# Per-step score maxima transposed on TensorE through a psA slot, then shipped to the query rows with two DMAs per step instead of eight

A Trainium2 kernel in raw Bass, reviewed for correctness before it was run.

## The reference

~~~python
import numpy as np
import jax
import jax.numpy as jnp
def _softmax(x, axis=-1):
    return jax.nn.softmax(x, axis=axis)
def _gelu(x):
    return jax.nn.gelu(x, approximate=True)
def _silu(x):
    return jax.nn.silu(x)
def _sigmoid(x):
    return jax.nn.sigmoid(x)
def _layernorm(x, axis=-1, eps=1e-05):
    m = jnp.mean(x, axis=axis, keepdims=True)
    v = jnp.var(x, axis=axis, keepdims=True)
    return (x - m) / jnp.sqrt(v + eps)
def _scatter_add(tgt, idx, src, axis=0):
    return tgt.at[idx].add(src)
def _segment_sum(src, seg, n):
    return jax.ops.segment_sum(src, seg, n)
kernel_name = 'mk_prb_d1_jaxref_r4_c800f6'
def setup_inputs(seed: int=0):
    np.random.seed(seed)
    _w = jnp.asarray
    def _L0_attn_setup():
        import jax, jax.numpy as jnp
        import numpy as np
        B, S, D = (2, 512, 256)
        N_HEADS, N_KV_HEADS = (16, 4)
        HEAD_DIM = D // N_HEADS
        KV_GROUPS = N_HEADS // N_KV_HEADS
        ROPE_BASE = 10000.0
        def _apply_rope(t, cos, sin):
            t1, t2 = jnp.split(t, 2, axis=-1)
            return jnp.concatenate([t1 * cos - t2 * sin, t1 * sin + t2 * cos], axis=-1)
        key = jax.random.key(seed)
        ks = jax.random.split(key, 5)
        s = 0.02
        return {'x': jax.random.normal(ks[0], (B, S, D), dtype=jnp.float32), 'wq': jax.random.normal(ks[1], (D, D), dtype=jnp.float32) * s, 'wk': jax.random.normal(ks[2], (D, N_KV_HEADS * HEAD_DIM), dtype=jnp.float32) * s, 'wv': jax.random.normal(ks[3], (D, N_KV_HEADS * HEAD_DIM), dtype=jnp.float32) * s, 'wo': jax.random.normal(ks[4], (D, D), dtype=jnp.float32) * s}
    _L0_attn_in = _L0_attn_setup()
    def _L0_ffn_setup():
        import jax, jax.numpy as jnp
        import numpy as np
        B, N, D = (4, 512, 256)
        SPARSITY = 0.01
        key = jax.random.key(seed)
        k1, k2, k3 = jax.random.split(key, 3)
        x = jax.random.normal(k1, (B, N, D), dtype=jnp.float32)
        spatial = jax.random.normal(k2, (D, D), dtype=jnp.float32) * 0.02
        freq = jnp.fft.fft(spatial, axis=-1)
        k = int(D * SPARSITY)
        mag = jnp.abs(freq)
        kth = jax.lax.top_k(mag, k)[0][:, -1:]
        w_sparse = jnp.where(mag >= kth, freq, 0.0 + 0j)
        bias = jax.random.normal(k3, (D,), dtype=jnp.float32) * 0.01
        return {'x': x, 'w_freq_real': jnp.real(w_sparse).astype(jnp.float32), 'w_freq_imag': jnp.imag(w_sparse).astype(jnp.float32), 'bias': bias}
    _L0_ffn_in = _L0_ffn_setup()
    _d = {'L0_attn_x': _L0_attn_in['x'], 'L0_attn_wq': _L0_attn_in['wq'], 'L0_attn_wk': _L0_attn_in['wk'], 'L0_attn_wv': _L0_attn_in['wv'], 'L0_attn_wo': _L0_attn_in['wo'], 'L0_ffn_w_freq_real': _L0_ffn_in['w_freq_real'], 'L0_ffn_w_freq_imag': _L0_ffn_in['w_freq_imag'], 'L0_ffn_bias': _L0_ffn_in['bias']}
    _x0 = _d['L0_attn_x']
    _d['L0_attn_x'] = jax.random.normal(jax.random.fold_in(jax.random.key(seed), 1), (2, 2048, 256), dtype=_x0.dtype)
    del _x0
    return _d
def reference(L0_attn_x, L0_attn_wq, L0_attn_wk, L0_attn_wv, L0_attn_wo, L0_ffn_w_freq_real, L0_ffn_w_freq_imag, L0_ffn_bias):
    def _L0_attn_ref(x, wq, wk, wv, wo):
        import jax, jax.numpy as jnp
        import numpy as np
        B, S, D = (2, 512, 256)
        N_HEADS, N_KV_HEADS = (16, 4)
        HEAD_DIM = D // N_HEADS
        KV_GROUPS = N_HEADS // N_KV_HEADS
        ROPE_BASE = 10000.0
        def _apply_rope(t, cos, sin):
            t1, t2 = jnp.split(t, 2, axis=-1)
            return jnp.concatenate([t1 * cos - t2 * sin, t1 * sin + t2 * cos], axis=-1)
        Bx, Sx, Dx = x.shape
        q = (x @ wq).reshape(Bx, Sx, N_HEADS, HEAD_DIM)
        k = (x @ wk).reshape(Bx, Sx, N_KV_HEADS, HEAD_DIM)
        v = (x @ wv).reshape(Bx, Sx, N_KV_HEADS, HEAD_DIM)
        half = HEAD_DIM // 2
        inv_freq = 1.0 / ROPE_BASE ** (jnp.arange(0, half, dtype=jnp.float32) / half)
        pos = jnp.arange(Sx, dtype=jnp.float32)
        ang = pos[:, None] * inv_freq[None, :]
        cos = jnp.cos(ang)[:, None, :]
        sin = jnp.sin(ang)[:, None, :]
        q = _apply_rope(q, cos, sin)
        k = _apply_rope(k, cos, sin)
        k = jnp.broadcast_to(k[:, :, None, :, :], (Bx, Sx, KV_GROUPS, N_KV_HEADS, HEAD_DIM)).reshape(Bx, Sx, N_HEADS, HEAD_DIM)
        v = jnp.broadcast_to(v[:, :, None, :, :], (Bx, Sx, KV_GROUPS, N_KV_HEADS, HEAD_DIM)).reshape(Bx, Sx, N_HEADS, HEAD_DIM)
        scale = 1.0 / jnp.sqrt(jnp.float32(HEAD_DIM))
        scores = jnp.einsum('bshd,bthd->bhst', q, k) * scale
        causal = jnp.tril(jnp.ones((Sx, Sx), dtype=bool))
        scores = jnp.where(causal[None, None, :, :], scores, jnp.float32(-jnp.inf))
        attn = jax.nn.softmax(scores, axis=-1)
        out = jnp.einsum('bhst,bthd->bshd', attn, v).reshape(Bx, Sx, Dx)
        return out @ wo
    def _L0_ffn_ref(x, w_freq_real, w_freq_imag, bias):
        import jax, jax.numpy as jnp
        import numpy as np
        B, N, D = (4, 512, 256)
        SPARSITY = 0.01
        w = jax.lax.complex(w_freq_real, w_freq_imag)
        x_freq = jnp.fft.fft(x, axis=-1)
        y_freq = jnp.einsum('bnd,do->bno', x_freq, w)
        y = jnp.real(jnp.fft.ifft(y_freq, axis=-1))
        return y + bias
    x = L0_attn_x
    xn = _layernorm(x, axis=-1)
    x = x + _L0_attn_ref(xn, L0_attn_wq, L0_attn_wk, L0_attn_wv, L0_attn_wo) + _L0_ffn_ref(xn, L0_ffn_w_freq_real, L0_ffn_w_freq_imag, L0_ffn_bias)
    return x
_drawn_inputs = setup_inputs
def setup_inputs(seed=0):
    import zlib
    import numpy as np
    out = dict(_drawn_inputs(seed))
    spreads = {}
    factors = {'L0_attn_wq': 8.0,
     'L0_attn_wk': 8.0,
     'L0_attn_wv': 8.0,
     'L0_attn_wo': 8.0,
     'L0_ffn_bias': 27.383}
    for name, (base, spread) in spreads.items():
        noise = np.random.default_rng([zlib.crc32(name.encode()), seed]).standard_normal(out[name].shape)
        drawn = base * np.exp(spread * noise) if base else spread * noise
        out[name] = jnp.asarray(drawn.astype(out[name].dtype))
    for name, factor in factors.items():
        out[name] = (out[name] * factor).astype(out[name].dtype)
    return out
~~~

## The kernel before

This version passed the check below.

Parts that the change does not touch are left out, as marked.

~~~python
import concourse.bass as bass
from concourse import mybir
from contextlib import ExitStack
def attention_fourier_block(nc, x, wq, wk, wv, wo, w_re, w_im, bias, dft, rope, out):
    fp32 = mybir.dt.float32
    bf16 = mybir.dt.bfloat16
    f32r = mybir.dt.float32r
    ALU = mybir.AluOpType
    ACT = mybir.ActivationFunctionType
    AX = mybir.AxisListType
    P = 128
    NB, SEQ, D = x.shape
    KV = 4
    HD = wk.shape[1] // KV
    NH = D // HD
    R = NH // KV
    N8 = HD // 2
    KD = KV * HD
    KC = D // P
    CH = 512
    CT = CH // P
    NJ = SEQ // CH
    CHUNKS = NB * NJ
    STEPS = CHUNKS * KV
    BTILES = SEQ // P
    ROWS = 3 * HD
    FULL = ROWS + 2
    HALF = 64
    KS = NJ + 1
    RING = 3
    STATS_AT = 1
    BESIDE = [4, 8, 12, 16] + [20, 24, 28, 32] + [36, 40, 44, 48] + [52, 56, 60, 62] + [66, 70, 74, 78] + [82, 86, 90, 94] + [96, 98, 100, 102] + [106] * 4
    STAGE_FIRST = (16, 17, 18, 19, 20)
    LAG = 2
    DEEP = 3
    VW = 32
    NEG = -1.0e30
    WARM = 44
    EPS = 1e-5
    QC0, KC0, VC0 = 0, D, D + P
    WCOLS = D + P + KD
    BY_HALF = (0, 2, 1, 3)
    USES = (4, 4, 2, 2)
    PART_ROWS = (0, 0, 1)
    KEY_ROWS = (0, 1, 0)
    x_v = x.rearrange("b (t p) d -> p (b t) d", p=P)
    out_v = out.rearrange("b (t p) d -> p (b t) d", p=P)
    scratch = nc.dram_tensor("parts_scratch", [CHUNKS, 2, D + KD, CH], fp32, kind="Internal").ap()
# ... lines 49 to 64 left out
    UNITS = [units(n // KV % NJ) for n in range(STEPS)]
    BEGIN = [0]
    for n in range(STEPS):
        BEGIN.append(BEGIN[-1] + len(UNITS[n]))
    TOTAL = BEGIN[STEPS]
# ... lines 70 to 74 left out
    A_USES, LAST_OF = [], []
# ... lines 76 to 78 left out
    OPENING = [("rope", 0, 0), ("rope", 1, 0), ("t", 0, 0), ("t", 0, 1), ("qk", 0), ("qk", 1), ("qk", 2)]
    OPENING += [("rope", m, k) for m in range(2) for k in range(1, NJ)]
    OPENING += [("v", 0), ("t", 1, 0), ("t", 1, 1), ("qk", 3)]
    def schedule():
# ... lines 83 to 93 left out
        aside_at, beside, asked = 0.0, 0, 0
        started, loads, waiting_x, norms = {3}, [], [], set()
        stage = [("qk", 4), ("v", 1), ("qk", 5)]
        stage += [("t", cc, c) if kind == "t" else (("qk", 3 * cc + c) if kind == "qk" else ("v", cc))
                 for cc in range(2, CHUNKS) for kind, c in (("t", 0), ("t", 1), ("qk", 0), ("qk", 1), ("qk", 2), ("v", 0))]
        back = [("e", cc, h) if kind == "e" else (("e2", cc, h) if kind == "e2" else ("e3", cc, h, i))
                for cc in range(CHUNKS) for h in range(2) for kind, i in (("e", 0), ("e2", 0), ("e3", 0), ("e3", 1))]
        normed = {}
        on_at = {}
        pooled = {}
        big = 1.0e9
        def add_pool(ready, rank, job):
            nonlocal asked
            asked += 1
            pool_jobs.append((ready, rank, asked, job))
        def run_pool(until):
            nonlocal pool_free
            while pool_jobs:
                at = max(pool_free, min(e[0] for e in pool_jobs))
                if at > until:
                    return
# ... lines 115 to 126 left out
                elif job[0] == "r":
# ... lines 128 to 135 left out
                    else:
                        parts_at[m] = pool_free
                        if m + 1 in qc_at and m + 1 not in started:
                            started.add(m + 1)
                            add_pool(max(pool_free, qc_at[m + 1]), 1.0, ("r", m + 1, 0))
                        issue_dma(pool_free, ("store", m))
                elif job[0] == "add":
                    _, cc, h, i = job
                    adds[cc, h, i] = pool_free
                    if i == 1:
                        issue_dma(pool_free, ("out", cc, h))
        def issue_dma(ready, job):
            nonlocal sp_free, dma_free
            start = max(sp_free, ready + 0.1)
            count = {"shift": 8, "store": 4, "kload": 6, "qload": 6, "out": 1, "x": 1}[job[0]]
            size = {"shift": 0.01, "store": 0.5, "kload": 0.8, "qload": 1.5, "out": 0.25, "x": 0.5}[job[0]]
            sp_free = start + count * (0.62 if job[0] in ("shift", "store") else 0.45)
            dma.append(job)
            if job[0] == "shift":
                shifted[job[1]] = sp_free + 2.3
                return
            dma_free = max(dma_free, start + 0.5) + size / 0.2
            landed = max(dma_free, sp_free) + 2.0
            if job[0] == "store":
                stored[job[1]] = landed
                m = job[1]
# ... lines 162 to 164 left out
            elif job[0] == "out":
                outs[job[1], job[2]] = landed
                if job[2] == 1 and job[1] + NJ < CHUNKS:
                    waiting_x.append((landed, job[1] + NJ))
            elif job[0] == "x":
                x_at[job[1]] = landed
            elif job[0] == "qload":
                q_ready[job[1]] = landed
        def run_dma():
# ... lines 174 to 191 left out
            for cc in range(2, CHUNKS):
                if cc not in norms and cc - 1 in xnT_at and cc in x_at and x_at[cc] <= now:
                    norms.add(cc)
                    add_pool(max(xnT_at[cc - 1], x_at[cc]), 1.5, ("n", cc))
        def full(kind, took, ready):
            nonlocal now, mode
            start = max(now, half[0], half[1], ready) + (0.15 if mode == "half" else 0.0)
            half[0] = half[1] = start + took
            now, mode = start + took - 0.1, kind
            return start + took + 0.12
        def rows(h, took, ready):
            nonlocal now, mode
            start = max(now, half[h], ready)
# ... lines 205 to 209 left out
            return start + took + 0.12
        def on_act(end, took, ready=0.0):
            nonlocal act
            act = max(act, end + 0.07, ready) + took
            return act
        def on_dve(end, took):
            nonlocal dve
            dve = max(dve, end + 0.07) + took
            return dve
        def bank_ready():
            return ring[len(ring) - RING] if len(ring) >= RING else 0.0
        def slot_ready():
            return slots[len(slots) - 2] if len(slots) >= 2 else 0.0
        def take(job, done):
# ... lines 224 to 271 left out
        def back_ready():
# ... lines 273 to 280 left out
            return max(on_at.get((cc, h), big), bank_ready())
        def do_b():
            nonlocal next_b
            g, k = next_b
# ... lines 285 to 298 left out
        def do_a():
# ... lines 300 to 304 left out
            per = len(heads) // 2
            end = rows(a_part, per * max(0.19, w * 0.00046) + (0.08 if diag else 0.0), a_ready())
            pe.append(("a", len(slots), a_part))
            if a_part == 1:
                a_part = 0
                return
            a_part = 1
            next_a += 1
            seq_a.append(use)
            slots.append(on_dve(end, 0.154 + 0.001042 * 2 * per * w) + 0.1)
            if use == LAST_OF[n]:
                dve += 0.95
                issue_dma(dve, ("shift", n))
                if n == STATS_AT:
                    dve += 6.5
        def do_v():
            nonlocal next_v
            g = next_v
            n, u = where(g)
            w = CH - UNITS[n][u][1]
            end = full("values", 2 * max(0.1, w * 0.00088), v_ready())
            pe.append(("pv", g))
            pv_at.append(end)
            next_v += 1
            if u == len(UNITS[n]) - 1:
                copied.append(on_act(end, 0.53))
        def do_stage():
            job = stage.pop(0)
            took = {"t": 0.45, "qk": 1.75, "v": 1.0}[job[0]]
# ... lines 334 to 349 left out
            else:
                take(job, on_act(end, 0.32))
        def do_back():
            job = back[0]
            ready = back_ready()
# ... lines 355 to 376 left out
        while next_v < TOTAL or back:
            run_pool(now)
            run_dma()
            ready = {"a": a_ready(), "b": b_ready(), "v": v_ready(), "s": stage_ready(), "e": back_ready()}
            soon = now + 0.05
            choice = None
            step = min(where(min(next_b[0], TOTAL - 1))[0], STEPS - 1)
            first_s = step in STAGE_FIRST and ready["s"] <= soon
            aside = "s" if first_s else ("e" if ready["e"] <= soon else ("s" if ready["s"] <= soon else None))
            if aside and beside >= BESIDE[step] and min(ready["a"], ready["b"], ready["v"]) < big:
                aside = None
            if a_part == 0:
                choice = "a" if not (ready["b"] <= soon and pe[-1][0] != "b") else "b"
            elif aside and pe and pe[-1][0] == "pv" and now - aside_at > 2.5 and act - now > 0.5:
                choice = aside
            elif ready["a"] <= soon and dve - now < 1.4:
                choice = "a"
            elif ready["b"] <= soon and act - now < 1.2:
                choice = "b"
            elif ready["v"] <= soon:
                choice = "v"
            elif aside:
                choice = aside
            elif ready["a"] <= soon:
                choice = "a"
            elif ready["b"] <= soon:
                choice = "b"
            else:
                first = min(ready.values())
                assert first < big, (ready, next_b, next_v, next_a, stage[:1], back[:1])
                choice = min(("a", "b", "v"), key=lambda k: ready[k])
                if ready[choice] > first + 1.0 and (beside < BESIDE[step] or ready[choice] == big):
                    choice = min(ready, key=lambda k: ready[k])
            if choice in ("s", "e"):
                aside_at = now
                beside += 1
            {"a": do_a, "b": do_b, "v": do_v, "s": do_stage, "e": do_back}[choice]()
        now += 1000.0
        run_pool(now)
        return pe, pool, dma, bank, seq_a
    PE_ORDER, POOL_ORDER, DMA_ORDER, BANK, SEQ_A = schedule()
    for k, job in enumerate(OPENING):
        BANK[job] = k
    LAST_USE = [SEQ_A.index(use) for use in LAST_OF]
    ROOTS_JOB = ("b", BEGIN[STATS_AT + 2], 0)
    ROOTS_BACK = next(job[1] for job in PE_ORDER[PE_ORDER.index(ROOTS_JOB):] if job[0] == "a") + 2
    ACT_ORDER, waiting = [], []
    for job in PE_ORDER:
        if job[0] == "pv":
            n, u = where(job[1])
            if u == 0:
                ACT_ORDER += waiting
                waiting = []
            if u == len(UNITS[n]) - 1:
                waiting.append(("sums", n))
        elif job[0] == "e":
            ACT_ORDER += waiting
            waiting = []
        elif job[0] != "a":
            ACT_ORDER.append(job)
            if job[0] == "b":
                ACT_ORDER += waiting
                waiting = []
    ACT_ORDER += waiting
    def back_job(e):
        return SEQ_A.index(("e", e // 2, e % 2))
    def last_bank(g):
        n, u = where(g)
        return BANK["s", g, UNITS[n][u][2] - 1]
    def diag_of(g):
        n, u = where(g)
        return UNITS[n][u][3]
    ctx = ExitStack()
    with ctx:
        def sb(name, shape, dt):
            return ctx.enter_context(nc.sbuf_tensor(name, shape, dt))
        def pb(name, shape, dt):
            return ctx.enter_context(nc.psum_tensor(name, shape, dt))
        def sem(name):
            return ctx.enter_context(nc.semaphore(name))
# ... lines 457 to 492 left out
        stat = sb("stat", [P, CHUNKS * CT, 2], fp32)
        var = sb("var", [P, CHUNKS * CT], fp32)
        std = sb("std", [P, CHUNKS * CT], fp32)
        rstd = sb("rstd", [P, CHUNKS * CT], fp32)
        tmp = sb("tmp", [P, CHUNKS * CT], fp32)
        tmp2 = sb("tmp2", [P, CHUNKS * CT], fp32)
        pmax = sb("pmax", [P, R, CT, NJ], fp32)
        smax = sb("smax", [P, R * CT], fp32)
        spart = sb("spart", [P, 2, 2, R * CT // 2], f32r)
        spartT = sb("spartT", [P, 2, 2 * R * CT], fp32)
        rl = sb("rl", [P, 2, NH], fp32)
        psA = pb("psA", [P, 4, 512], fp32)
        psS = pb("psS", [P, RING, 512], fp32)
        psO = pb("psO", [P, 512], fp32)
        S = {name: sem(name) for name in (
            "wqk_in", "wv_in", "rope_in", "rest_in", "dft_in", "bias_in", "wo_in", "x_two_in",
            "ident_ready", "const_ready", "ones_ready", "rep_ready", "rest_ready", "negated", "w_ready", "dft_first", "t_copied", "dft_second", "m_copied",
            "bn_ready", "stat_ready", "var_ready", "std_ready", "newton",
            "xn_first", "xn_ready", "bias_added",
            "first_turn", "first_sum", "first_parts", "turn_done", "parts_done", "stored_0", "stored_1",
            "q_first_in", "q_in_0", "q_in_1", "k_in_0", "k_in_1",
            "bank_full", "bank_free", "a_full", "a_free", "pv_done", "o_copied", "diag_masked",
            "smax_ready", "spart_ready", "spartT_ready", "shift_in_0", "shift_in_1",
            "rl_ready", "o_normed", "out_ready", "out_stored")}
        x_in = [sem(f"x_in{c}") for c in range(NJ)]
        stored = (S["stored_0"], S["stored_1"])
        q_in = (S["q_in_0"], S["q_in_1"])
        k_in = (S["k_in_0"], S["k_in_1"])
        shift_in = (S["shift_in_0"], S["shift_in_1"])
        def tile_of(m, t):
            return rep_first[:, m, t] if t < CT else (rep_cos, rep_sin)[m][:, t - CT]
        def slot_of(cc):
# ... lines 525 to 531 left out
        FIRST = (0, 1, 2)
# ... lines 533 to 540 left out
        def _(sp):
            def store(m):
                if m in FIRST:
                    sp.wait_ge(S["first_parts"], 2 * FIRST.index(m) + 2)
                else:
                    sp.wait_ge(S["parts_done"], 2 * turned_by_pool(m) + 2)
# ... lines 547 to 549 left out
                for half in range(2):
                    for part in range(2):
                        rows = scratch[cc, part, at:at + w * HD, :].rearrange("(h m n) s -> m h n s", m=2, n=N8)
                        sp.dma_start(rows[half], parts[half * HALF:half * HALF + w * N8, m % 2, part, :].bitcast(fp32)).then_inc(stored[m % 2], 16)
            def load_k(cc):
                sp.wait_ge(stored[3 * cc % 2], 16 * (stores_before(3 * cc) + 4))
# ... lines 556 to 571 left out
            def load_first_q(t, rest):
                m = 1 + t
                sp.wait_ge(stored[m % 2], 16 * (stores_before(m) + 4))
                steps = slice(1, KV) if rest else slice(0, 1)
                at = slice(t * P + 2 * HD, (t + 1) * P) if rest else slice(t * P, t * P + 2 * HD)
                for row, part in enumerate(PART_ROWS):
                    sp.dma_start(q_st[t * HALF + row * HD:t * HALF + (row + 1) * HD, steps, :, :].rearrange("d g r s -> d (g r) s").bitcast(fp32),
                                 scratch[0, part, at, :].rearrange("(h d) s -> d h s", d=HD)).then_inc(q_in[0] if rest else S["q_first_in"], 16)
            def load_shift(n):
                sp.wait_ge(S["spartT_ready"], n + 1)
                for t in range(2):
                    rows = q_st[t * HALF + ROWS:t * HALF + FULL, n % (2 * KV), :, :].bitcast(fp32)
                    rows = rows.rearrange("o r (i k s) -> o (r i) k s", i=CT, k=CT)
                    for k in range(CT):
                        sp.dma_start(rows[:, :, k, :], spartT[32 * k + 16 * t:32 * k + 16 * (t + 1), n % 2, :]).then_inc(shift_in[n % 2], 16)
            def store_out(cc, h):
                sp.wait_ge(S["out_ready"], CT * cc + 2 * h + 2)
                sp.dma_start(out_v[:, CT * cc + 2 * h:CT * cc + 2 * h + 2, :], x_sb[:, xt(cc, 2 * h):xt(cc, 2 * h) + 2, :]).then_inc(S["out_stored"], 16)
            for m in range(2):
                sp.dma_start(rope_sb[:, m, 0:CT, :], rope[m, 0:CH, :].rearrange("(t p) n -> p t n", p=P)).then_inc(S["rope_in"], 16)
            for i in range(CT):
                sp.dma_start(x_sb[:, i:i + 1, :], x_v[:, i:i + 1, :]).then_inc(x_in[0], 16)
            sp.dma_start(wq_raw, wq.rearrange("(c p) n -> p c n", p=P)).then_inc(S["wqk_in"], 16)
            sp.dma_start(wk_raw, wk.rearrange("(c p) n -> p c n", p=P)).then_inc(S["wqk_in"], 16)
# ... lines 596 to 631 left out
        def _(pool):
            def half(t):
                return slice(t * HALF, (t + 1) * HALF)
            def ones_rows(slot, t):
                nc.gpsimd.memset(k_st[t * HALF + 32:(t + 1) * HALF, slot, :, :].bitcast(fp32), -1.0).then_inc(S["ones_ready"], 1)
                pool.wait_ge(S["ones_ready"], 2 * slot + t + 1)
            nc.gpsimd.memset(ident[:, :], 0.0).then_inc(S["ident_ready"], 1)
            pool.wait_ge(S["ident_ready"], 1)
            nc.gpsimd.affine_select(out=ident[:, :], in_=ident[:, :], compare_op=ALU.not_equal, fill=1.0, base=0,
# ... lines 641 to 647 left out
            for t in range(2):
# ... lines 649 to 653 left out
                for h in range(2):
                    nc.gpsimd.affine_select(out=mask_r[half(t), h, :], in_=mask_r[half(t), h, :], compare_op=ALU.is_ge, fill=NEG, base=0,
                                            pattern=[[-1, HALF]], channel_multiplier=1).then_inc(S["const_ready"], 1)
                pool.wait_ge(S["const_ready"], made + 4)
                nc.gpsimd.affine_select(out=mask_l[half(t), 1, 0:HALF], in_=mask_l[half(t), 1, 0:HALF], compare_op=ALU.not_equal, fill=1.0, base=-(HALF - 1),
                                        pattern=[[0, HALF]], channel_multiplier=1).then_inc(S["const_ready"], 1)
                nc.gpsimd.affine_select(out=mask_r[half(t), 1, :], in_=mask_r[half(t), 1, :], compare_op=ALU.not_equal, fill=NEG, base=-(HALF - 1),
                                        pattern=[[0, HALF]], channel_multiplier=1).then_inc(S["const_ready"], 1)
                pool.wait_ge(S["const_ready"], made + 6)
            def normalise(cc):
# ... lines 664 to 679 left out
            def rotate(m, s):
# ... lines 681 to 687 left out
                elif s == 1:
                    pool.wait_ge(S["turn_done"], base + 1)
                    nc.gpsimd.tensor_tensor(turn[0:HALF, 1, :], qc[HALF:P, m % 2, :], sin_sb[HALF:P, span], ALU.mult).then_inc(S["turn_done"], 1)
                    pool.wait_ge(S["turn_done"], base + 2)
                elif s == 2:
                    pool.wait_ge(S["turn_done"], base + 2)
                    nc.gpsimd.tensor_tensor(turn[HALF:P, 1, :], qc[0:HALF, m % 2, :], sin_sb[0:HALF, span], ALU.mult).then_inc(S["turn_done"], 1)
                    pool.wait_ge(S["turn_done"], base + 3)
                elif s == 3:
# ... lines 697 to 705 left out
            def add_out(cc, h, i):
                pool.wait_ge(S["bank_free"], BANK["e3", cc, h, i] + 1)
                pool.wait_ge(S["bias_added"], cc + 1)
                rows = x_sb[:, xt(cc, 2 * h + i), :]
                nc.gpsimd.tensor_tensor(rows, rows, e3_sb[:, i, :], ALU.add).then_inc(S["out_ready"], 1)
            def mask_diag(g):
                n, u = where(g)
# ... lines 713 to 762 left out
        def _(act):
            def tables(m, k):
# ... lines 765 to 769 left out
                else:
# ... lines 771 to 774 left out
                    else:
                        nc.scalar.activation(rest[0:HALF], bank[0:HALF], ACT.Copy)
                        nc.scalar.activation(rest[HALF:P], bank[HALF:P], ACT.Copy, scale=-1.0).then_inc(S["bank_free"], 1)
            def copy_xnT(cc, c):
                act.wait_ge(S["bank_full"], BANK["t", cc, c] + 1)
# ... lines 780 to 782 left out
            def copy_qk(m):
                act.wait_ge(S["bank_full"], BANK["qk", m] + 1)
                if m - 2 in FIRST:
                    act.wait_ge(S["first_turn"], 3 * FIRST.index(m - 2) + 3)
                elif m >= 2:
                    act.wait_ge(S["turn_done"], 4 * turned_by_pool(m - 2) + 3)
# ... lines 789 to 822 left out
            def copy_sums(n):
                act.wait_ge(S["pv_done"], BEGIN[n + 1])
                if n >= 2 * KV:
                    act.wait_ge(S["a_full"], back_job(2 * (n // KV - 2) + 1) + 1)
                if n == 0:
                    act.wait_ge(S["bn_ready"], CHUNKS * CT)
# ... lines 829 to 851 left out
            for c in range(KC):
                act.wait_ge(S["dft_second"], c + 1)
                nc.scalar.activation(m_sb[:, c, :], psA[:, c, 0:D], ACT.Copy).then_inc(S["m_copied"], 1)
            copy_qk(3)
            roots(2 * CT, BTILES, 2)
# ... lines 857 to 874 left out
        def _(dve):
            def moments(lo, hi, k):
                for t in range(lo, hi):
# ... lines 878 to 881 left out
                    else:
                        if t == BTILES:
                            dve.wait_ge(S["x_two_in"], 16)
                        rows = x_two[:, t - BTILES, :]
                    nc.vector.bn_stats(bn[:, t, :], rows).then_inc(S["bn_ready"], 1)
                dve.wait_ge(S["bn_ready"], hi)
                for t in range(lo, hi):
                    nc.vector.bn_aggr(stat[:, t, :], bn[:, t, :]).then_inc(S["stat_ready"], 1)
                dve.wait_ge(S["stat_ready"], hi)
                nc.vector.tensor_scalar(var[:, lo:hi], stat[:, lo:hi, 1], EPS, None, ALU.add).then_inc(S["var_ready"], 1)
            def newton(lo, hi, k):
                bt = slice(lo, hi)
                dve.wait_ge(S["std_ready"], k + 1)
                nc.vector.reciprocal(tmp[:, bt], std[:, bt]).then_inc(S["newton"], 1)
                dve.wait_ge(S["newton"], 5 * k + 1)
                nc.vector.tensor_tensor(tmp2[:, bt], tmp[:, bt], tmp[:, bt], ALU.mult).then_inc(S["newton"], 1)
                dve.wait_ge(S["newton"], 5 * k + 2)
                nc.vector.tensor_tensor(std[:, bt], tmp2[:, bt], var[:, bt], ALU.mult).then_inc(S["newton"], 1)
                dve.wait_ge(S["newton"], 5 * k + 3)
                nc.vector.tensor_scalar(tmp2[:, bt], std[:, bt], -0.5, 1.5, ALU.mult, ALU.add).then_inc(S["newton"], 1)
                dve.wait_ge(S["newton"], 5 * k + 4)
                nc.vector.tensor_tensor(rstd[:, bt], tmp[:, bt], tmp2[:, bt], ALU.mult).then_inc(S["newton"], 1)
            def rotate(m):
                dve.wait_ge(S["bank_free"], BANK["qk", m] + 1)
                span = slice(m // 3 * CH, (m // 3 + 1) * CH)
                k = FIRST.index(m)
                if k > 0:
                    dve.wait_ge(S["first_parts"], 2 * k)
                nc.vector.tensor_tensor(turn_0[0:HALF, 1, :], qc[HALF:P, m % 2, :], sin_sb[HALF:P, span], ALU.mult).then_inc(S["first_turn"], 1)
                nc.vector.tensor_tensor(turn_0[HALF:P, 1, :], qc[0:HALF, m % 2, :], sin_sb[0:HALF, span], ALU.mult).then_inc(S["first_turn"], 1)
                nc.vector.tensor_tensor(turn_0[:, 0, :], qc[:, m % 2, :], cos_sb[:, span], ALU.mult).then_inc(S["first_turn"], 1)
                dve.wait_ge(S["first_turn"], 3 * k + 3)
                nc.vector.tensor_tensor(turn_0[:, 0, :], turn_0[:, 0, :], turn_0[:, 1, :], ALU.add).then_inc(S["first_sum"], 1)
                dve.wait_ge(S["first_sum"], k + 1)
                if m >= 2:
                    dve.wait_ge(stored[m % 2], 16 * stores_before(m))
                nc.vector.tensor_copy(parts[:, m % 2, 0, :], turn_0[:, 0, :]).then_inc(S["first_parts"], 1)
                dve.wait_ge(S["first_parts"], 2 * k + 1)
                nc.vector.tensor_tensor(parts[:, m % 2, 1, :], turn_0[:, 0, :], parts[:, m % 2, 0, :].bitcast(fp32), ALU.subtract).then_inc(S["first_parts"], 1)
            def reduce(v):
                _, n, m, (heads, i, q) = SEQ_A[v]
                j = n // KV % NJ
                two = 2 * (v % 2)
                if m == 0 and n > 0:
                    dve.wait_ge(S["smax_ready"], n)
                dve.wait_ge(S["a_full"], v + 1)
                per = len(heads) // 2
                if q == j:
                    w = (i + 1) * P
                    to = pmax[:, heads[0]:heads[-1] + 1:heads[1] - heads[0], i, q].rearrange("p (o h) -> p o h", h=per)
                    nc.vector.reduce_max(to, psA[:, two:two + 2, 0:per * w].rearrange("p o (h s) -> p o h s", h=per), AX.X).then_inc(S["a_free"], 1)
                else:
                    nc.vector.reduce_max(pmax[:, heads[0]:heads[0] + 3:2, i, q], psA[:, two:two + 2, :], AX.X).then_inc(S["a_free"], 1)
            def shift(n, v):
                j = n // KV % NJ
                dve.wait_ge(S["a_free"], v + 1)
                if n > 0:
                    dve.wait_ge(S["spart_ready"], 2 * n)
                nc.vector.reduce_max(smax[:, :], pmax[:, :, :, 0:j + 1].rearrange("p r i q -> p (r i) q"), AX.X).then_inc(S["smax_ready"], 1)
                dve.wait_ge(S["smax_ready"], n + 1)
                if n > 0:
                    dve.wait_ge(S["spartT_ready"], n)
                halves = smax[:, :].rearrange("p (t x) -> p t x", t=2)
                nc.vector.tensor_copy(spart[:, :, 0, :], halves).then_inc(S["spart_ready"], 1)
                dve.wait_ge(S["spart_ready"], 2 * n + 1)
                nc.vector.tensor_tensor(spart[:, :, 1, :], halves, spart[:, :, 0, :].bitcast(fp32), ALU.subtract).then_inc(S["spart_ready"], 1)
                dve.wait_ge(S["spart_ready"], 2 * n + 2)
                if n >= 2:
                    dve.wait_ge(shift_in[n % 2], 32 * CT * (n // 2))
                nc.vector.transpose(spartT[:, n % 2, :], spart[:, :, :, :].bitcast(fp32).rearrange("p t k c -> p (t k c)")).then_inc(S["spartT_ready"], 1)
            def normalise_out(v):
                _, cc, h = SEQ_A[v]
                e = 2 * cc + h
                two = 2 * (v % 2)
                dve.wait_ge(S["a_full"], v + 1)
                o = psA[:, two:two + 2, :].rearrange("p i (g w) -> p i g w", w=VW)
                if e > 0:
                    dve.wait_ge(S["a_free"], back_job(e - 1) + 1)
                nc.vector.reciprocal(rl[:, :, :].rearrange("p i (g o) -> p i g o", o=1), o[:, :, :, HD:HD + 1]).then_inc(S["rl_ready"], 1)
                dve.wait_ge(S["rl_ready"], e + 1)
                if e > 0:
                    dve.wait_ge(S["bank_full"], BANK[("e2", cc, 0) if h == 1 else ("e2", cc - 1, 1)] + 1)
                for i in range(2):
                    o = psA[:, two + i, :].rearrange("p (g r w) -> p g r w", g=KV, r=R)
                    nc.vector.tensor_tensor(o_n[:, i, :].rearrange("p (r g d) -> p g r d", r=R, g=KV), o[:, :, :, 0:HD],
                                            rl[:, i, :].rearrange("p (g r o) -> p g r o", g=KV, o=1).broadcast_to([P, KV, R, HD]),
                                            ALU.mult).then_inc(S["o_normed"] if i == 0 else S["a_free"], 1)
            def spread(m):
                source = rope_sb[:, m, 0:CT, :].rearrange("p t (o n) -> p t o n", o=1).broadcast_to([P, CT, P // N8 // 2, N8])
                for h in range(2):
                    to = rep_first[:, m, :, h * N8:(h + 1) * N8, :]
                    if m == 1 and h == 1:
                        nc.vector.tensor_scalar(to, source, -1.0, None, ALU.mult).then_inc(S["rep_ready"], 1)
                    else:
                        nc.vector.tensor_copy(to, source).then_inc(S["rep_ready"], 1)
            def normalise(cc):
                for i in range(CT):
                    t = CT * cc + i
                    nc.vector.tensor_scalar(xn[:, i, :], x_sb[:, t, :], stat[:, t, 0:1], rstd[:, t:t + 1], ALU.subtract, ALU.mult).then_inc(S["xn_first"], 1)
            dve.wait_ge(S["rope_in"], 32)
            spread(0)
# ... lines 983 to 1000 left out
            dve.wait_ge(S["dft_in"], 48)
            nc.vector.tensor_scalar(wf[:, 2], wf[:, 0], -1.0, None, ALU.mult).then_inc(S["negated"], 1)
            moments(CT, 2 * CT, 1)
            rotate(0)
# ... lines 1005 to 1008 left out
            normalise(1)
            rotate(2)
            moments(2 * CT, BTILES, 2)
            newton(2 * CT, BTILES, 2)
            for v in range(len(SEQ_A)):
                if v == ROOTS_BACK:
                    newton(BTILES, CHUNKS * CT, 3)
                if SEQ_A[v][0] == "e":
                    normalise_out(v)
                else:
                    reduce(v)
                    if v in LAST_USE:
                        n = LAST_USE.index(v)
                        shift(n, v)
                        if n == STATS_AT:
                            moments(BTILES, CHUNKS * CT, 3)
        @block.tensor
        def _(pe):
            mm = nc.tensor.matmul
            def bank_of(job):
                at = BANK[job]
                if at >= RING:
                    pe.wait_ge(S["bank_free"], at - RING + 1)
                return psS[:, at % RING, :]
            def slot_free(v):
                if v >= 2:
                    pe.wait_ge(S["a_free"], v - 1)
                else:
                    pe.wait_ge(S["m_copied"], KC)
# ... lines 1038 to 1065 left out
            def a_use(v, o):
# ... lines 1067 to 1078 left out
                bank = psA[:, two + o, :]
                lo = (heads[o * per] // 2) * HALF
                for k in range(per):
                    last = mm(bank[:, k * w:(k + 1) * w], q_st[lo:lo + ROWS, n % (2 * KV), heads[o * per + k] % 2, i * P:(i + 1) * P],
                              k_st[lo:lo + ROWS, slot_of(cc - j + q), g, 0:w], start=(k == 0), stop=q != j)
                if q == j:
                    for h in range(2):
                        to = bank[:, 0:per * w].rearrange("p (k s) -> p k s", k=per)[:, :, w - P + h * HALF:w - P + (h + 1) * HALF]
                        last = mm(to, mask_l[lo:lo + HALF, h, :], mask_r[lo:lo + HALF, h:h + 1, :].broadcast_to([HALF, per, HALF]), start=False, stop=h == 1)
                if o == 0:
                    last.then_inc(S["a_full"], 1)
            def o_back(v):
                _, cc, h = SEQ_A[v]
                pe.wait_ge(S["o_copied"], KV * (cc + 1))
                two = slot_free(v)
                for i in range(2):
                    for g in range(KV):
                        last = nc.tensor.transpose(psA[:, two + i, g * P:(g + 1) * P], oraw[:, cc % 2 * KV + g, (2 * h + i) * P:(2 * h + i + 1) * P], ident[:, :])
                last.then_inc(S["a_full"], 1)
            def on_back(cc, h):
                pe.wait_ge(S["o_normed"], 2 * cc + h + 1)
                pe.wait_ge(S["a_free"], back_job(2 * cc + h) + 1)
                bank = bank_of(("e2", cc, h))
                for i in range(2):
# ... lines 1103 to 1110 left out
                    mm(bank[:, 0:D], xnT[:, cc % 3, c, t * P:(t + 1) * P], m_sb[:, c, :], start=(c == 0), stop=False)
                for c in range(KC):
                    last = mm(bank[:, 0:D], o_nT[:, i, c * P:(c + 1) * P], wo_sb[:, c, :], start=False, stop=(c == KC - 1))
                last.then_inc(S["bank_full"], 1)
            def scores(g, k):
                n, u = where(g)
                tile, s0, count, _ = UNITS[n][u]
                kv, hp, w = n % KV, R // count, CH - s0
                if u == 0 and k == 0:
                    pe.wait_ge(shift_in[n % 2], 32 * CT * (n // 2 + 1))
                bank = bank_of(("s", g, k))
                for h in range(hp):
                    r = BY_HALF[k] if hp == 1 else k * hp + h
                    lo = (r // 2) * HALF
                    last = mm(bank[:, h * w:(h + 1) * w], k_st[lo:lo + FULL, key_slot(n, tile), kv, tile % CT * P:(tile % CT + 1) * P],
                              q_st[lo:lo + FULL, n % (2 * KV), r % 2, s0:CH], start=True, stop=True)
                last.then_inc(S["bank_full"], 1)
            def values(g):
                n, u = where(g)
# ... lines 1130 to 1182 left out
            for job in PE_ORDER:
# ... lines 1184 to 1186 left out
                    a_use(job[1], job[2])
                elif job[0] == "pv":
                    values(job[1])
                elif job[0] == "t":
                    to_xnT(job[1], job[2])
                elif job[0] == "qk":
                    project_qk(job[1])
                elif job[0] == "v":
                    project_v(job[1])
                elif job[0] == "e":
                    o_back(job[1])
                elif job[0] == "e2":
                    on_back(job[1], job[2])
                else:
                    project_out(job[1], job[2], job[3])
_INS = ["L0_attn_x", "L0_attn_wq", "L0_attn_wk", "L0_attn_wv", "L0_attn_wo",
        "L0_ffn_w_freq_real", "L0_ffn_w_freq_imag", "L0_ffn_bias"]
def kernel(**inputs):
    import numpy as _np
# ... lines 1206 to 1210 left out
    def give(name, a):
        arrays[name] = a
        args.append(nc.dram_tensor(name, a.shape, _mybir.dt.from_np(a.dtype), kind="ExternalInput").ap())
    for name in _INS:
        give(f"in_{name}", _np.ascontiguousarray(inputs[name]))
    N = 256
# ... lines 1217 to 1221 left out
    out = nc.dram_tensor("out_0", (2, 2048, 256), _mybir.dt.float32, kind="ExternalOutput").ap()
# ... lines 1223 to 1226 left out
~~~

## The change

The row maxima of each step, split into a high and a low part, must reach two extra rows of `q_st` laid out along the query axis. The old path used VectorE's 32×32 block transpose, so each step needed eight small DMAs. The new path transposes the whole [128, 32] tile on TensorE into a psA slot and copies it to a [32, 2, 128] `spartT`, so two DMAs per step suffice. The transpose becomes a job "m" in the schedule model and in SEQ_A, which keeps the a_full/a_free slot protocol and lets the `spartT_ready` semaphore go.

~~~diff
--- before.py
+++ after.py
@@ -99,8 +99,9 @@
         back = [("e", cc, h) if kind == "e" else (("e2", cc, h) if kind == "e2" else ("e3", cc, h, i))
                 for cc in range(CHUNKS) for h in range(2) for kind, i in (("e", 0), ("e2", 0), ("e3", 0), ("e3", 1))]
         normed = {}
         on_at = {}
+        turning = []
         pooled = {}
         big = 1.0e9
         def add_pool(ready, rank, job):
             nonlocal asked
@@ -146,9 +147,9 @@
                         issue_dma(pool_free, ("out", cc, h))
         def issue_dma(ready, job):
             nonlocal sp_free, dma_free
             start = max(sp_free, ready + 0.1)
-            count = {"shift": 8, "store": 4, "kload": 6, "qload": 6, "out": 1, "x": 1}[job[0]]
+            count = {"shift": 2, "store": 4, "kload": 6, "qload": 6, "out": 1, "x": 1}[job[0]]
             size = {"shift": 0.01, "store": 0.5, "kload": 0.8, "qload": 1.5, "out": 0.25, "x": 0.5}[job[0]]
             sp_free = start + count * (0.62 if job[0] in ("shift", "store") else 0.45)
             dma.append(job)
             if job[0] == "shift":
@@ -312,12 +313,19 @@
             next_a += 1
             seq_a.append(use)
             slots.append(on_dve(end, 0.154 + 0.001042 * 2 * per * w) + 0.1)
             if use == LAST_OF[n]:
-                dve += 0.95
-                issue_dma(dve, ("shift", n))
+                dve += 0.7
+                turning.append((dve + 0.05, n))
                 if n == STATS_AT:
                     dve += 6.5
+        def do_turn():
+            ready, n = turning.pop(0)
+            pe.append(("m", len(slots)))
+            end = full("full", 0.2, max(ready, slot_ready()))
+            seq_a.append(("m", n))
+            slots.append(on_dve(end, 0.3) + 0.1)
+            issue_dma(dve, ("shift", n))
         def do_v():
             nonlocal next_v
             g = next_v
             n, u = where(g)
@@ -384,9 +392,11 @@
             first_s = step in STAGE_FIRST and ready["s"] <= soon
             aside = "s" if first_s else ("e" if ready["e"] <= soon else ("s" if ready["s"] <= soon else None))
             if aside and beside >= BESIDE[step] and min(ready["a"], ready["b"], ready["v"]) < big:
                 aside = None
-            if a_part == 0:
+            if turning and a_part == 1 and max(turning[0][0], slot_ready()) <= soon:
+                choice = "m"
+            elif a_part == 0:
                 choice = "a" if not (ready["b"] <= soon and pe[-1][0] != "b") else "b"
             elif aside and pe and pe[-1][0] == "pv" and now - aside_at > 2.5 and act - now > 0.5:
                 choice = aside
             elif ready["a"] <= soon and dve - now < 1.4:
@@ -401,17 +411,20 @@
                 choice = "a"
             elif ready["b"] <= soon:
                 choice = "b"
             else:
+                ready["m"] = max(turning[0][0], slot_ready()) if turning else big
                 first = min(ready.values())
-                assert first < big, (ready, next_b, next_v, next_a, stage[:1], back[:1])
-                choice = min(("a", "b", "v"), key=lambda k: ready[k])
+                if first == big:
+                    now += 0.2
+                    continue
+                choice = min(("a", "b", "v", "m"), key=lambda k: ready[k])
                 if ready[choice] > first + 1.0 and (beside < BESIDE[step] or ready[choice] == big):
                     choice = min(ready, key=lambda k: ready[k])
             if choice in ("s", "e"):
                 aside_at = now
                 beside += 1
-            {"a": do_a, "b": do_b, "v": do_v, "s": do_stage, "e": do_back}[choice]()
+            {"a": do_a, "b": do_b, "v": do_v, "s": do_stage, "e": do_back, "m": do_turn}[choice]()
         now += 1000.0
         run_pool(now)
         return pe, pool, dma, bank, seq_a
     PE_ORDER, POOL_ORDER, DMA_ORDER, BANK, SEQ_A = schedule()
@@ -431,14 +444,16 @@
                 waiting.append(("sums", n))
         elif job[0] == "e":
             ACT_ORDER += waiting
             waiting = []
-        elif job[0] != "a":
+        elif job[0] not in ("a", "m"):
             ACT_ORDER.append(job)
             if job[0] == "b":
                 ACT_ORDER += waiting
                 waiting = []
     ACT_ORDER += waiting
+    def turn_job(n):
+        return SEQ_A.index(("m", n))
     def back_job(e):
         return SEQ_A.index(("e", e // 2, e % 2))
     def last_bank(g):
         n, u = where(g)
@@ -498,9 +513,9 @@
         tmp2 = sb("tmp2", [P, CHUNKS * CT], fp32)
         pmax = sb("pmax", [P, R, CT, NJ], fp32)
         smax = sb("smax", [P, R * CT], fp32)
         spart = sb("spart", [P, 2, 2, R * CT // 2], f32r)
-        spartT = sb("spartT", [P, 2, 2 * R * CT], fp32)
+        spartT = sb("spartT", [2 * R * CT, 2, P], fp32)
         rl = sb("rl", [P, 2, NH], fp32)
         psA = pb("psA", [P, 4, 512], fp32)
         psS = pb("psS", [P, RING, 512], fp32)
         psO = pb("psO", [P, 512], fp32)
@@ -511,9 +526,9 @@
             "xn_first", "xn_ready", "bias_added",
             "first_turn", "first_sum", "first_parts", "turn_done", "parts_done", "stored_0", "stored_1",
             "q_first_in", "q_in_0", "q_in_1", "k_in_0", "k_in_1",
             "bank_full", "bank_free", "a_full", "a_free", "pv_done", "o_copied", "diag_masked",
-            "smax_ready", "spart_ready", "spartT_ready", "shift_in_0", "shift_in_1",
+            "smax_ready", "spart_ready", "shift_in_0", "shift_in_1",
             "rl_ready", "o_normed", "out_ready", "out_stored")}
         x_in = [sem(f"x_in{c}") for c in range(NJ)]
         stored = (S["stored_0"], S["stored_1"])
         q_in = (S["q_in_0"], S["q_in_1"])
@@ -577,14 +592,12 @@
                 for row, part in enumerate(PART_ROWS):
                     sp.dma_start(q_st[t * HALF + row * HD:t * HALF + (row + 1) * HD, steps, :, :].rearrange("d g r s -> d (g r) s").bitcast(fp32),
                                  scratch[0, part, at, :].rearrange("(h d) s -> d h s", d=HD)).then_inc(q_in[0] if rest else S["q_first_in"], 16)
             def load_shift(n):
-                sp.wait_ge(S["spartT_ready"], n + 1)
+                sp.wait_ge(S["a_free"], turn_job(n) + 1)
                 for t in range(2):
-                    rows = q_st[t * HALF + ROWS:t * HALF + FULL, n % (2 * KV), :, :].bitcast(fp32)
-                    rows = rows.rearrange("o r (i k s) -> o (r i) k s", i=CT, k=CT)
-                    for k in range(CT):
-                        sp.dma_start(rows[:, :, k, :], spartT[32 * k + 16 * t:32 * k + 16 * (t + 1), n % 2, :]).then_inc(shift_in[n % 2], 16)
+                    rows = q_st[t * HALF + ROWS:t * HALF + FULL, n % (2 * KV), :, :].bitcast(fp32).rearrange("o r (i s) -> o (r i) s", i=CT)
+                    sp.dma_start(rows, spartT[t * R * CT:(t + 1) * R * CT, n % 2, :]).then_inc(shift_in[n % 2], 16)
             def store_out(cc, h):
                 sp.wait_ge(S["out_ready"], CT * cc + 2 * h + 2)
                 sp.dma_start(out_v[:, CT * cc + 2 * h:CT * cc + 2 * h + 2, :], x_sb[:, xt(cc, 2 * h):xt(cc, 2 * h) + 2, :]).then_inc(S["out_stored"], 16)
             for m in range(2):
@@ -939,17 +952,18 @@
                     dve.wait_ge(S["spart_ready"], 2 * n)
                 nc.vector.reduce_max(smax[:, :], pmax[:, :, :, 0:j + 1].rearrange("p r i q -> p (r i) q"), AX.X).then_inc(S["smax_ready"], 1)
                 dve.wait_ge(S["smax_ready"], n + 1)
                 if n > 0:
-                    dve.wait_ge(S["spartT_ready"], n)
+                    dve.wait_ge(S["a_full"], turn_job(n - 1) + 1)
                 halves = smax[:, :].rearrange("p (t x) -> p t x", t=2)
                 nc.vector.tensor_copy(spart[:, :, 0, :], halves).then_inc(S["spart_ready"], 1)
                 dve.wait_ge(S["spart_ready"], 2 * n + 1)
                 nc.vector.tensor_tensor(spart[:, :, 1, :], halves, spart[:, :, 0, :].bitcast(fp32), ALU.subtract).then_inc(S["spart_ready"], 1)
-                dve.wait_ge(S["spart_ready"], 2 * n + 2)
+            def copy_shift(n, v):
+                dve.wait_ge(S["a_full"], v + 1)
                 if n >= 2:
-                    dve.wait_ge(shift_in[n % 2], 32 * CT * (n // 2))
-                nc.vector.transpose(spartT[:, n % 2, :], spart[:, :, :, :].bitcast(fp32).rearrange("p t k c -> p (t k c)")).then_inc(S["spartT_ready"], 1)
+                    dve.wait_ge(shift_in[n % 2], 32 * (n // 2))
+                nc.vector.tensor_copy(spartT[:, n % 2, :], psA[0:2 * R * CT, 2 * (v % 2), 0:P]).then_inc(S["a_free"], 1)
             def normalise_out(v):
                 _, cc, h = SEQ_A[v]
                 e = 2 * cc + h
                 two = 2 * (v % 2)
@@ -1014,8 +1028,10 @@
                 if v == ROOTS_BACK:
                     newton(BTILES, CHUNKS * CT, 3)
                 if SEQ_A[v][0] == "e":
                     normalise_out(v)
+                elif SEQ_A[v][0] == "m":
+                    copy_shift(SEQ_A[v][1], v)
                 else:
                     reduce(v)
                     if v in LAST_USE:
                         n = LAST_USE.index(v)
@@ -1086,8 +1102,13 @@
                         to = bank[:, 0:per * w].rearrange("p (k s) -> p k s", k=per)[:, :, w - P + h * HALF:w - P + (h + 1) * HALF]
                         last = mm(to, mask_l[lo:lo + HALF, h, :], mask_r[lo:lo + HALF, h:h + 1, :].broadcast_to([HALF, per, HALF]), start=False, stop=h == 1)
                 if o == 0:
                     last.then_inc(S["a_full"], 1)
+            def turn_maxima(v):
+                n = SEQ_A[v][1]
+                pe.wait_ge(S["spart_ready"], 2 * n + 2)
+                two = slot_free(v)
+                nc.tensor.transpose(psA[0:2 * R * CT, two, 0:P], spart[:, :, :, :].bitcast(fp32).rearrange("p t k c -> p (t k c)"), ident[:, :]).then_inc(S["a_full"], 1)
             def o_back(v):
                 _, cc, h = SEQ_A[v]
                 pe.wait_ge(S["o_copied"], KV * (cc + 1))
                 two = slot_free(v)
@@ -1116,9 +1137,9 @@
                 n, u = where(g)
                 tile, s0, count, _ = UNITS[n][u]
                 kv, hp, w = n % KV, R // count, CH - s0
                 if u == 0 and k == 0:
-                    pe.wait_ge(shift_in[n % 2], 32 * CT * (n // 2 + 1))
+                    pe.wait_ge(shift_in[n % 2], 32 * (n // 2 + 1))
                 bank = bank_of(("s", g, k))
                 for h in range(hp):
                     r = BY_HALF[k] if hp == 1 else k * hp + h
                     lo = (r // 2) * HALF
@@ -1192,8 +1213,10 @@
                 elif job[0] == "qk":
                     project_qk(job[1])
                 elif job[0] == "v":
                     project_v(job[1])
+                elif job[0] == "m":
+                    turn_maxima(job[1])
                 elif job[0] == "e":
                     o_back(job[1])
                 elif job[0] == "e2":
                     on_back(job[1], job[2])
~~~

## The check

The check is the build for the chip, then a run in the instruction-level simulator with its race detector on. The run must end, and the outputs must be finite and agree with the reference within bounds. The ways it can end:

A. it passes
B. a data race: two accesses to the same memory (SBUF, PSUM or DRAM) that nothing orders, a PSUM bank conflict among them
C. a semaphore race: a wait that different increments can meet, or an increment or clear that is not ordered with a wait and can change what the wait sees
D. deadlock or hang: instructions wait on each other for ever, whether the build finds the cycle, the simulator stops, or the run times out
E. NaN or inf turns up in an output or on the way
F. wrong values: finite, but they differ from the reference by more than the check allows
G. a read of memory that was never written or still holds another tile's data, or an access out of bounds
H. the build refuses the kernel: no space, an operand or instruction that the hardware rules do not allow, or a check of the builder such as low-precision accumulation
I. the chip stops the program with an error

## The review, before the run

**psA slots.** Each SEQ_A entry must raise `a_full` and `a_free` once. "m" raises `a_full` on its single transpose and `a_free` on its single `tensor_copy`. `do_turn` appends one entry each to `pe`, `seq_a` and `slots`, so `("m", len(slots))` matches the SEQ_A index. It runs only when `a_part == 1`, so it never splits an "a" pair. In the else branch this also holds, because `elif a_part == 0` comes first. The write goes to the bank from `slot_free(v)`, and the copy reads bank `2 * (v % 2)`. Entry v-2 has been freed by then. The next "a" use opens its bank with `start=(k == 0)`, so the leftover written-bits do not matter.

**spart.** VectorE writes it and TensorE reads it after `spart_ready >= 2n+2`, which is both writes. The overwrite at step n+1 waits `a_full >= turn_job(n) + 1`. `smax` is rewritten only after `spart_ready >= 2n`.

**Deadlock through spart.** `shift(n)` at LAST_USE[n] waits for turn n-1. This cycles only if turn n-1 sits more than two entries after LAST_USE[n]. A step has at least 1+1+2+2 = 6 uses, and "m" has first priority once its time and slot are ready. It therefore lands a few uses after LAST_USE[n-1].

**spartT and shift_in.** Each step now issues 2 DMAs, which add 32. `scores` waits `32 * (n // 2 + 1)` and `copy_shift` waits `32 * (n // 2)`. For n=2 that is 32, exactly load 0; for n=4 it is 64. Load n cannot start before load n-2 has fully landed, so two loads never mix on one semaphore. SP waits `a_free >= turn_job(n) + 1`. Only VectorE raises `a_free`, in order, so that value means this copy.

**q_st rows.** Scores n-8 precede turn n on TensorE, and the chain a_full, copy, a_free, SP orders the new write after the old read.

**Layout.** The column of `spart` is 16t + 8k + c with c = 4(r%2) + i. The transpose makes that the partition. Source `spartT[t * R * CT:(t + 1) * R * CT]` is 16 rows of 128. The destination `o (r i) s` is 2×8×128 with o = k and column 128i + s. This equals the old result with the 32-blocks joined. The flat 16-row source against a 2×8 destination is the form the old DMA already used.

**Dtypes and rules.** Input is `[128, 32]` fp32 by bitcast, output is 32 partitions × 128 fp32 starting at partition 0. `ident` is already used for transposes into psA in `o_back`. The Trainium skill's PSUM page says a transpose writes the input dtype uncast, so the f32r-rounded high and low parts survive. All 32 columns of `spart` are written, so no NaN enters.

**Statistics step.** `copy_shift(1)` now follows `moments(BTILES, ...)`, so that shift is later. `copy_sums(0)` waits for all `bn_ready`, and those come at LAST_USE[1]. The moments need no later TensorE or ScalarE work, and the `spart_ready` that turn 1 needs is raised before them. Scores of step 1 come after turn 1. This costs time and makes no cycle.

**newton.** ROOTS_JOB needs shift 3, so turn 3 precedes it. ROOTS_BACK is at least two entries past the first later "a" index, so VectorE has served turn 3 before it waits for the roots.

**Derived orders.** ACT_ORDER skips "m", the VectorE loop dispatches it before `reduce`, and TensorE dispatches it to `turn_maxima`. BANK is not touched by "m".

**Space.** `spartT` grows from 256 B to 1024 B per partition. The other allocations are partly hidden, so this cannot be fully closed. PSUM is unchanged at 4 + 3 + 1 banks.

**Least trusted place.** The schedule model: the assert became `now += 0.2; continue`, which could spin if nothing ever becomes ready, and the hidden `b_ready` must return `big` while `shifted` lacks n. Advancing `now` releases pool and DMA events, and pending turns have a finite time, so progress is expected. All orders come from one causal call sequence, which argues against a cycle.

Chances: A 0.77, B 0.03, C 0.02, D 0.08, E 0.01, F 0.02, G 0.01, H 0.05, I 0.01.

Forecast: A

## The result

The version deadlocked.

~~~text
DeadlockException: Deadlock detected!
simulate(): machine quiescent with 68 timeline(s) still parked — deadlock:
  core 0 I-1428: parked on SemWait { wait: SyncWait { sync_type: semaphore, id: 139, ant_name: Some("bank_full"), wait_mode: sem_ge_imm, wait_value: Some(21), wait_reg: None }, receive_overhead_ns: 8 }
  core 0 I-1430: parked on DeviceAcquire { device: Engine { engine: Activation, component: WAIT_STAGE }, role: OTHER, parts: DeviceParts { mask: 65535, mode: 0 } }
  core 0 I-1432: parked on DeviceAcquire { device: Engine { engine: Activation, component: WAIT_STAGE }, role: OTHER, parts: DeviceParts { mask: 65535, mode: 0 } }
  core 0 I-1434: parked on DeviceAcquire { device: Engine { engine: Activation, component: WAIT_STAGE }, role: OTHER, parts: DeviceParts { mask: 65535, mode: 0 } }
  core 0 I-1436: parked on DeviceAcquire { device: Engine { engine: Activation, component: WAIT_STAGE }, role: OTHER, parts: DeviceParts { mask: 65535, mode: 0 } }
  core 0 I-1438: parked on DeviceAcquire { device: Engine { engine: Activation, component: WAIT_STAGE }, role: OTHER, parts: DeviceParts { mask: 65535, mode: 0 } }
  core 0 I-143: parked on SemWait { wait: SyncWait { sync_type: semaphore, id: 142, ant_name: Some("a_free"), wait_mode: sem_ge_imm, wait_value: Some(25), wait_reg: None }, receive_overhead_ns: 0 }
  core 0 I-1440: parked on DeviceAcquire { device: Engine { engine: Activation, component: WAIT_STAGE }, role: OTHER, parts: DeviceParts { mask: 65535, mode: 0 } }
  core 0 I-1442: parked on DeviceAcquire { device: Engine { engine: Activation, component: WAIT_STAGE }, role: OTHER, parts: DeviceParts { mask: 65535, mode: 0 } }
  core 0 I-1444: parked on DeviceAcquire { device: Engine { engine: Activation, component: WAIT_STAGE }, role: OTHER, parts: DeviceParts { mask: 65535, mode: 0 } }
  core 0 I-4562: parked on SemWait { wait: SyncWait { sync_type: semaphore, id: 141, ant_name: Some("a_full"), wait_mode: sem_ge_imm, wait_value: Some(25), wait_reg: None }, receive_overhead_ns: 7 }
  core 0 I-4564: parked on DeviceAcquire { device: Engine { engine: DVE, component: WAIT_STAGE }, role: OTHER, parts: DeviceParts { mask: 65535, mode: 0 } }
  core 0 I-4566: parked on DeviceAcquire { device: Engine { engine: DVE, component: WAIT_STAGE }, role: OTHER, parts: DeviceParts { mask: 65535, mode: 0 } }
  cor
~~~

## The repair

A later version passed the same check. Against the failing version:

~~~diff
--- before.py
+++ after.py
@@ -387,38 +387,41 @@
             run_dma()
             ready = {"a": a_ready(), "b": b_ready(), "v": v_ready(), "s": stage_ready(), "e": back_ready()}
             soon = now + 0.05
             choice = None
             step = min(where(min(next_b[0], TOTAL - 1))[0], STEPS - 1)
             first_s = step in STAGE_FIRST and ready["s"] <= soon
             aside = "s" if first_s else ("e" if ready["e"] <= soon else ("s" if ready["s"] <= soon else None))
             if aside and beside >= BESIDE[step] and min(ready["a"], ready["b"], ready["v"]) < big:
                 aside = None
-            if turning and a_part == 1 and max(turning[0][0], slot_ready()) <= soon:
+            turn_at = max(turning[0][0], slot_ready()) if turning else big
+            if a_part == 1 and turning and (turning[0][0] <= now + 0.3 or next_a == len(A_USES) or A_USES[next_a] == LAST_OF[A_USES[next_a][1]]):
+                ready["a"] = big
+            if a_part == 1 and turn_at <= soon:
                 choice = "m"
             elif a_part == 0:
                 choice = "a" if not (ready["b"] <= soon and pe[-1][0] != "b") else "b"
             elif aside and pe and pe[-1][0] == "pv" and now - aside_at > 2.5 and act - now > 0.5:
                 choice = aside
             elif ready["a"] <= soon and dve - now < 1.4:
                 choice = "a"
             elif ready["b"] <= soon and act - now < 1.2:
                 choice = "b"
             elif ready["v"] <= soon:
                 choice = "v"
             elif aside:
                 choice = aside
             elif ready["a"] <= soon:
                 choice = "a"
             elif ready["b"] <= soon:
                 choice = "b"
             else:
-                ready["m"] = max(turning[0][0], slot_ready()) if turning else big
+                ready["m"] = turn_at
                 first = min(ready.values())
                 if first == big:
                     now += 0.2
                     continue
                 choice = min(("a", "b", "v", "m"), key=lambda k: ready[k])
                 if ready[choice] > first + 1.0 and (beside < BESIDE[step] or ready[choice] == big):
                     choice = min(ready, key=lambda k: ready[k])
             if choice in ("s", "e"):
                 aside_at = now
~~~

## Which parts matter

Each of these was run through the same check:

- only the part of the repair at lines 396 to 396 (from `if turning and a_part == 1 and max(turning[0][0], slot_ready()) <= soo`) of the failing version: passed the check

## Why

**The two waits that collide.** VectorE walks SEQ_A in order. At LAST_USE[n] it runs `reduce(v)` and then `shift(n, v)`, which now contains `dve.wait_ge(S["a_full"], turn_job(n - 1) + 1)`. TensorE can issue entry v only after `pe.wait_ge(S["a_free"], v - 1)`, so it runs at most two entries ahead of VectorE.

Let L = LAST_USE[n]. `reduce(L)` raises `a_free` to L+1 before `shift(n)`, so TensorE can issue entries L+1 and L+2. Entry L+3 needs `a_free >= L+2`, which only VectorE's work on entry L+1 gives, and that comes after `shift(n)` in its code. If turn n-1 sits at L+3 or later, the two engines wait on each other for ever. Nothing printed of `schedule()` forbids that position: `do_a` schedules LAST_OF[n] without asking whether turn n-1 has been placed.

**Why the turn came so late.** "m" has priority only when `max(turning[0][0], slot_ready()) <= soon`, that is, when the maxima and the slot are both ready within 0.05 of `now`, and then only if `a_part == 1`. For a 512-wide use the model charges VectorE 0.154 + 0.001042·1024 ≈ 1.22, and TensorE about 0.63 for both parts on the diagonal. The slot is then likely to be still in the future and, unless other work is ready, the choice falls to the last branch.

There "m" is ready at `max(turning[0][0], slot_ready())`. If `a_ready` is bounded by the same slot, the two tie wherever the slot is the later term, and `min(("a", "b", "v", "m"), ...)` returns "a". Each such "a" moves the slot on again, so the turn starves. (`a_ready` is not printed; the tie is inferred.)

**Matching the message.** A diagonal step has 1+1+2+2 = 6 uses, hence 24 for the four steps of the first chunk. VectorE waits for `a_full` 25. I-143 waits for `a_free` 25, which fits SP in `load_shift` with `turn_job(n)` = 24.

The simplest fit is turn 0 at index 24, after every use of the first chunk. Then LAST_USE[1] = 11. VectorE parks in `shift(1)`, with `a_free` at 12. TensorE has filled entries 12 and 13 and needs `a_free >= 13` for entry 14, so `a_full` stops at 14.

SP, holding `load_shift(0)`, waits for the copy of entry 24. No shift lands and no scores run. OPENING takes banks 0 to 16. If the numbering goes on from there with ("qk", 4), ("v", 1), ("qk", 5), ScalarE's wait for `bank_full` 21 can be for the first scores.

**The repair.** Line 396's replacement sets `ready["a"] = big`, between pairs and with a turn pending, while that turn is due within 0.3, or the next use is the last of its step, or no use is left. The second clause puts turn n-1 before LAST_USE[n] in SEQ_A, provided the uses stand in step order. The wait in `shift` then never looks ahead, so this cures the cycle; no wait was weakened.

The run of that part alone passed. `turn_at` and the rewritten `if` state the old condition again. The other hunk, `ready["m"] = turn_at`, puts the same value under a name and changes nothing. Whether either clause alone is enough was not run.

**Not settled.** TensorE's line is cut off in the message, so its parking place is derived. Turn 1 at index 24 would also deadlock, since LAST_USE[2] would be 18. The colliding waits are the same in both cases.

## On a chip

It would hang a chip too: the waits are in the emitted program, and the skill's "PSUM — Partial Sum Buffer" page says the VectorE queue is strict FIFO, so nothing would step past the wait in `shift`. The page "Debugging Trainium Hangs" lists an unsatisfiable set of semaphore waits as a cause of a hang; no chip run is shown.

## The review in hindsight

The review found the exact condition: "This cycles only if turn n-1 sits more than two entries after LAST_USE[n]." It then closed it with "'m' has first priority once its time and slot are ready. It therefore lands a few uses after LAST_USE[n-1]." That step went wrong.

The review named the slot, but did not ask when it would be ready by `soon`. Where VectorE is the slower side, the slot can still be in the future, and then the last branch can decide. The printed tuple `("a", "b", "v", "m")` puts "m" last, so a tie between "a" and "m" does not go to "m". Comparing the model's costs for a wide use, about 1.22 on VectorE against 0.63 on TensorE, would have shown that the last branch could not be left out of the argument.

The closing argument, "All orders come from one causal call sequence," assumed that the model contains every wait in the program. It does not: `do_a` at LAST_OF[n] has no term for turn n-1, while `shift` waits for it. The review did name the schedule model as the least trusted place, but for a spin of the `continue` loop and for the hidden `b_ready`, and gave D only 0.08.

## What to carry to other kernels

When work moves to another engine and its old consumer now waits for a later entry of a shared in-order sequence, write down the largest index at which that entry may stand and find the line of the scheduler that enforces it. A priority that is tested only when a resource is already free may enforce nothing while the resource is the bottleneck; follow the fallback branch and its tie order too. Check that every wait in the emitted code has a counterpart in the model that makes the order.
